# FFN tail and hand-over from output projection: more v2 staging slots, earlier centering of the first gate/up weights, residual adds on GpSimd, regrouped layer-norm statistics, split last store

A Trainium2 kernel in raw Bass for eight cores, reviewed for correctness before it was run.

## The reference

~~~python
import numpy as np
import jax
import jax.numpy as jnp
def _softmax(x, axis=-1):
    return jax.nn.softmax(x, axis=axis)
def _gelu(x):
    return jax.nn.gelu(x, approximate=True)
def _silu(x):
    return jax.nn.silu(x)
def _sigmoid(x):
    return jax.nn.sigmoid(x)
def _layernorm(x, axis=-1, eps=1e-5):
    m = jnp.mean(x, axis=axis, keepdims=True)
    v = jnp.var(x, axis=axis, keepdims=True)
    return (x - m) / jnp.sqrt(v + eps)
def _scatter_add(tgt, idx, src, axis=0):
    return tgt.at[idx].add(src)
def _segment_sum(src, seg, n):
    return jax.ops.segment_sum(src, seg, n)
kernel_name = 'mk_seq_postln_d1_jaxref_2048_bb01e1'
def setup_inputs(seed: int = 0):
    np.random.seed(seed)
    _w = jnp.asarray
    def _L0_attn_setup():
        import jax, jax.numpy as jnp
        import numpy as np
        D_MODEL = 2048
        N_HEADS = 16
        HEAD_DIM = D_MODEL // N_HEADS
        WINDOW = 256
        G = 16
        LN_EPS = 1e-05
        def _sparse_mask(T, dtype=jnp.float32):
            i = jnp.arange(T)[:, None]
            j = jnp.arange(T)[None, :]
            band = (j <= i) & (j >= i - WINDOW + 1)
            neg = jnp.array(-jnp.inf, dtype)
            mask = jnp.full((G + T, G + T), neg, dtype)
            mask = mask.at[:G, :].set(0.0)
            mask = mask.at[:, :G].set(0.0)
            mask = mask.at[G:, G:].set(jnp.where(band, jnp.array(0.0, dtype), neg))
            return mask
        key = jax.random.key(seed)
        ks = jax.random.split(key, 6)
        B, T, D = (2, 2048, D_MODEL)
        s = 1.0 / np.sqrt(D)
        return {'x': jax.random.normal(ks[0], (B, T, D), jnp.float32), 'global_tokens': jax.random.normal(ks[1], (1, G, D), jnp.float32) * 0.02, 'ln_scale': jnp.ones((D,), jnp.float32), 'ln_bias': jnp.zeros((D,), jnp.float32), 'Wq': jax.random.normal(ks[2], (D, D), jnp.float32) * s, 'Wk': jax.random.normal(ks[3], (D, D), jnp.float32) * s, 'Wv': jax.random.normal(ks[4], (D, D), jnp.float32) * s, 'Wo': jax.random.normal(ks[5], (D, D), jnp.float32) * s}
    _L0_attn_in = _L0_attn_setup()
    def _L0_ffn_setup():
        import jax, jax.numpy as jnp
        import numpy as np
        DIM = 2048
        HID = 5632
        ZERO_POINT = 128.0
        def _qlinear(x, wq, scale):
            W = (wq.astype(jnp.float32) - ZERO_POINT) * scale[:, None]
            return jnp.einsum('bsd,hd->bsh', x, W)
        key = jax.random.key(seed)
        ks = jax.random.split(key, 7)
        B, S = (4, 2048)
        sg = jax.random.uniform(ks[1], (HID,)) * (0.02 / np.sqrt(DIM)) + 0.0001
        su = jax.random.uniform(ks[3], (HID,)) * (0.02 / np.sqrt(DIM)) + 0.0001
        sd = jax.random.uniform(ks[5], (DIM,)) * (0.02 / np.sqrt(HID)) + 0.0001
        return {'x': jax.random.normal(ks[0], (B, S, DIM), dtype=jnp.float32), 'wq_gate': jax.random.randint(ks[2], (HID, DIM), 0, 256, dtype=jnp.int32), 's_gate': sg, 'wq_up': jax.random.randint(ks[4], (HID, DIM), 0, 256, dtype=jnp.int32), 's_up': su, 'wq_down': jax.random.randint(ks[6], (DIM, HID), 0, 256, dtype=jnp.int32), 's_down': sd}
    _L0_ffn_in = _L0_ffn_setup()
    _d = {
        "L0_attn_x": _L0_attn_in["x"],
        "L0_attn_global_tokens": _L0_attn_in["global_tokens"],
        "L0_attn_ln_scale": _L0_attn_in["ln_scale"],
        "L0_attn_ln_bias": _L0_attn_in["ln_bias"],
        "L0_attn_Wq": _L0_attn_in["Wq"],
        "L0_attn_Wk": _L0_attn_in["Wk"],
        "L0_attn_Wv": _L0_attn_in["Wv"],
        "L0_attn_Wo": _L0_attn_in["Wo"],
        "L0_ffn_wq_gate": _L0_ffn_in["wq_gate"],
        "L0_ffn_s_gate": _L0_ffn_in["s_gate"],
        "L0_ffn_wq_up": _L0_ffn_in["wq_up"],
        "L0_ffn_s_up": _L0_ffn_in["s_up"],
        "L0_ffn_wq_down": _L0_ffn_in["wq_down"],
        "L0_ffn_s_down": _L0_ffn_in["s_down"],
    }
    _x0 = _d["L0_attn_x"]
    _d["L0_attn_x"] = jax.random.normal(jax.random.fold_in(jax.random.key(seed), 1), (8, 2048, 2048), dtype=_x0.dtype)
    del _x0
    return _d
def reference(L0_attn_x, L0_attn_global_tokens, L0_attn_ln_scale, L0_attn_ln_bias, L0_attn_Wq, L0_attn_Wk, L0_attn_Wv, L0_attn_Wo, L0_ffn_wq_gate, L0_ffn_s_gate, L0_ffn_wq_up, L0_ffn_s_up, L0_ffn_wq_down, L0_ffn_s_down):
    def _L0_attn_ref(x, global_tokens, ln_scale, ln_bias, Wq, Wk, Wv, Wo):
        import jax, jax.numpy as jnp
        import numpy as np
        D_MODEL = 2048
        N_HEADS = 16
        HEAD_DIM = D_MODEL // N_HEADS
        WINDOW = 256
        G = 16
        LN_EPS = 1e-05
        def _sparse_mask(T, dtype=jnp.float32):
            i = jnp.arange(T)[:, None]
            j = jnp.arange(T)[None, :]
            band = (j <= i) & (j >= i - WINDOW + 1)
            neg = jnp.array(-jnp.inf, dtype)
            mask = jnp.full((G + T, G + T), neg, dtype)
            mask = mask.at[:G, :].set(0.0)
            mask = mask.at[:, :G].set(0.0)
            mask = mask.at[G:, G:].set(jnp.where(band, jnp.array(0.0, dtype), neg))
            return mask
        B, T, D = x.shape
        residual = x
        mu = jnp.mean(x, axis=-1, keepdims=True)
        var = jnp.mean(jnp.square(x - mu), axis=-1, keepdims=True)
        xn = (x - mu) * jax.lax.rsqrt(var + LN_EPS) * ln_scale + ln_bias
        g = jnp.broadcast_to(global_tokens, (B, G, D))
        xg = jnp.concatenate([g, xn], axis=1)
        def proj(W):
            return (xg @ W.T).reshape(B, G + T, N_HEADS, HEAD_DIM)
        Q, K, V = (proj(Wq), proj(Wk), proj(Wv))
        scale = HEAD_DIM ** (-0.5)
        scores = jnp.einsum('bqhd,bkhd->bhqk', Q, K) * scale
        scores = scores + _sparse_mask(T, scores.dtype)[None, None]
        attn = jax.nn.softmax(scores, axis=-1)
        out = jnp.einsum('bhqk,bkhd->bqhd', attn, V).reshape(B, G + T, D)
        out = out[:, G:] @ Wo.T
        return out + residual
    def _L0_ffn_ref(x, wq_gate, s_gate, wq_up, s_up, wq_down, s_down):
        import jax, jax.numpy as jnp
        import numpy as np
        DIM = 2048
        HID = 5632
        ZERO_POINT = 128.0
        def _qlinear(x, wq, scale):
            W = (wq.astype(jnp.float32) - ZERO_POINT) * scale[:, None]
            return jnp.einsum('bsd,hd->bsh', x, W)
        gate = _qlinear(x, wq_gate, s_gate)
        gate = jax.nn.silu(gate)
        up = _qlinear(x, wq_up, s_up)
        return _qlinear(gate * up, wq_down, s_down)
    x = L0_attn_x
    x = _layernorm(x + _L0_attn_ref(x, L0_attn_global_tokens, L0_attn_ln_scale, L0_attn_ln_bias, L0_attn_Wq, L0_attn_Wk, L0_attn_Wv, L0_attn_Wo), axis=-1)
    x = _layernorm(x + _L0_ffn_ref(x, L0_ffn_wq_gate, L0_ffn_s_gate, L0_ffn_wq_up, L0_ffn_s_up, L0_ffn_wq_down, L0_ffn_s_down), axis=-1)
    return x
~~~

## The kernel before

This version passed the check below.

~~~python
import numpy as np
import ml_dtypes
import concourse.bass as bass
import concourse.mybir as mybir
from concourse.bass_utils import run_bass_kernel_spmd
F32 = mybir.dt.float32
BF16 = mybir.dt.bfloat16
I32 = mybir.dt.int32
AX = mybir.AxisListType
AF = mybir.ActivationFunctionType
ALU = mybir.AluOpType
bfdt = ml_dtypes.bfloat16
D = 2048
T = 2048
NH = 16
HD = 128
G = 16
HID = 5632
NHB = HID // 128
NCK = NHB // 4
WIN = 256
NT = T // 128
NB = T // 512
ND = D // 128
EPS = 1e-5
QSCALE = float(HD) ** -0.5
NEG = -1.0e30
KB = 1024
SW = 400
class Sem:
    def __init__(self, nc, name):
        self.g = nc.semaphore(name)
        self.h = self.g.__enter__()
        self.n = 0
    @property
    def tok(self):
        return (self, self.n)
class Queues:
    def __init__(self, done):
        self.done = done
        self.q = {w: [] for w in ("pe", "dve", "act", "sp", "pool")}
        self.seen = {}
    def _need(self, who, toks):
        need = []
        for tk in toks:
            if tk is not None and tk[1] > self.seen.get((who, tk[0]), 0):
                self.seen[(who, tk[0])] = tk[1]
                need.append(tk)
        return need
    def op(self, who, fn, *toks, inc=True):
        need = self._need(who, toks)
        sem = self.done[who] if inc else None
        if sem is not None:
            sem.n += 1
        self.q[who].append((need, fn, sem, 1))
        return (sem, sem.n) if sem is not None else None
    def dma(self, who, sem, out, in_, *toks):
        need = self._need(who, toks)
        sem.n += 16
        self.q[who].append((need, lambda e: e.dma_start(out=out, in_=in_), sem, 16))
        return (sem, sem.n)
    def wait(self, who, *toks):
        self.q[who].append((self._need(who, toks), None, None, 0))
    def emit(self, blk):
        for who, put in (("pe", blk.tensor), ("dve", blk.vector), ("act", blk.scalar),
                         ("sp", blk.sync), ("pool", blk.gpsimd)):
            def body(e, items=self.q[who]):
                for need, fn, sem, k in items:
                    for s, n in need:
                        e.wait_ge(s.h, n)
                    if fn is not None:
                        ins = fn(e)
                        if sem is not None:
                            ins.then_inc(sem.h, k)
            put(body)
def build_nc():
    nc = bass.Bass("TRN2", target_bir_lowering=False)
    x_in = nc.dram_tensor("x", [T, D], F32, kind="ExternalInput").ap()
    g_in = nc.dram_tensor("g", [128, ND * G], F32, kind="ExternalInput").ap()
    lnw_in = nc.dram_tensor("lnw", [128, ND], F32, kind="ExternalInput").ap()
    lnb_in = nc.dram_tensor("lnb", [128, ND], F32, kind="ExternalInput").ap()
    wq_in = nc.dram_tensor("wq", [NH, 128, D], F32, kind="ExternalInput").ap()
    wk_in = nc.dram_tensor("wk", [NH, 128, D], F32, kind="ExternalInput").ap()
    wv_in = nc.dram_tensor("wv", [NH // 2, 128, ND * 256], F32, kind="ExternalInput").ap()
    wo_in = nc.dram_tensor("wo", [4, 128, ND * 512], F32, kind="ExternalInput").ap()
    wg_in = nc.dram_tensor("wg", [NHB, 128, D], I32, kind="ExternalInput").ap()
    wu_in = nc.dram_tensor("wu", [NHB, 128, D], I32, kind="ExternalInput").ap()
    wd_in = nc.dram_tensor("wd", [4, NCK, 128, 2048], I32, kind="ExternalInput").ap()
    sg_in = nc.dram_tensor("sgv", [128, NHB], F32, kind="ExternalInput").ap()
    su_in = nc.dram_tensor("suv", [128, NHB], F32, kind="ExternalInput").ap()
    sd_in = nc.dram_tensor("sdv", [128, D], F32, kind="ExternalInput").ap()
    id_in = nc.dram_tensor("ident", [128, 128], BF16, kind="ExternalInput").ap()
    mk_in = nc.dram_tensor("mask", [128, 256], F32, kind="ExternalInput").ap()
    out_dram = nc.dram_tensor("out", [T, D], F32, kind="ExternalOutput").ap()
    r2_dram = nc.dram_tensor("r2sp", [T, D], F32, kind="Internal").ap()
    ao_dram = nc.dram_tensor("aosp", [NH, 128, T], BF16, kind="Internal").ap()
    v2_dram = nc.dram_tensor("v2sp", [4, 8, 128, 512], F32, kind="Internal").ap()
    def sems(name, n):
        return [Sem(nc, "%s%d" % (name, i)) for i in range(n)]
    s_c = Sem(nc, "s_c")
    s_g = Sem(nc, "s_g")
    s_sd = Sem(nc, "s_sd")
    s_x = sems("s_x", 4)
    s_wqk = sems("s_wqk", 4)
    s_wv = Sem(nc, "s_wv")
    s_ao = sems("s_ao", 2)
    s_wos = sems("s_wos", 4)
    s_aob = sems("s_aob", 3)
    s_xr = sems("s_xr", 2)
    s_r2s = sems("s_r2s", 2)
    s_gu = sems("s_gu", 3)
    s_wd = sems("s_wd", 10)
    s_v2s = sems("s_v2s", 3)
    s_v2l = sems("s_v2l", 2)
    s_r2l = sems("s_r2l", 2)
    s_r2b = sems("s_r2b", 8)
    s_out = sems("s_out", 2)
    Q = Queues({"pe": Sem(nc, "s_pe"), "dve": Sem(nc, "s_dve"), "act": Sem(nc, "s_act"),
                "sp": None, "pool": None})
    op, dma = Q.op, Q.dma
    from contextlib import ExitStack
    outer = ExitStack()
    def sba(name, cols, dt):
        return outer.enter_context(nc.sbuf_tensor(name, [128, cols], dt))
    ident = sba("identt", 128, BF16)
    lnw = sba("lnwt", ND, F32)
    lnb = sba("lnbt", ND, F32)
    sgt = sba("sgtt", NHB, F32)
    sut = sba("sutt", NHB, F32)
    epsv = sba("epsvt", 1, F32)
    smt = sba("smt", 8 * 32, F32)
    pb = [outer.enter_context(nc.psum_tensor("pb%d" % i, [128, 512], F32)) for i in range(8)]
    base = (nc.sbuf_base + 63) // 64 * 64
    def at(name, cols, dt, off):
        return nc.alloc_sbuf_tensor_at(name, [128, cols], dt, offset=base + off)
    X2, HM, GU, WD, TP, SD = 0, 64 * KB, 152 * KB, 176 * KB, 192 * KB, 196 * KB
    xnfm = at("xnfmt", ND * T, BF16, X2)
    xt = [at("xt%d" % i, D, F32, HM + 8 * KB * i) for i in range(4)]
    n1 = [at("n1t%d" % i, D, BF16, HM + 32 * KB + 4 * KB * i) for i in range(8)]
    wqk = [at("wqkt%d" % i, D, BF16, HM + 64 * KB + 4 * KB * i) for i in range(4)]
    wvt = at("wvt", ND * 256, BF16, WD + 8 * KB)
    qb = [at("qbt%d" % i, T, BF16, GU + (16 - 16 * i) * KB) for i in range(2)]
    kb = [at("kbt%d" % i, T, BF16, GU + (20 - 16 * i) * KB) for i in range(2)]
    vb = [at("vbt%d" % i, NT * 256, BF16, (WD, GU + 8 * KB)[i]) for i in range(2)]
    A0 = HM + 80 * KB
    sm = [at("smx%d" % i, SW, F32, A0 + 1600 * i) for i in range(3)]
    pt = [at("ptt%d" % i, 512, BF16, A0 + 4800 + 1024 * i) for i in range(3)]
    A1 = TP
    pn = [at("pnt%d" % i, 512, BF16, A1 + 1024 * i) for i in range(3)]
    aostg = [at("aostg%d" % i, 512, BF16, A1 + 3072 + 1024 * i) for i in range(2)]
    vg = [at("vgt%d" % i, 256, BF16, A1 + 5120 + 512 * i) for i in range(2)]
    kg = [at("kgt%d" % i, G, BF16, A1 + 6144 + 64 * i) for i in range(2)]
    rsum = [at("rsumt%d" % i, 4, F32, A1 + 6272 + 32 * i) for i in range(3)]
    mask = at("maskt", 256, F32, A1 + 6400)
    g_fm = at("g_fmt", ND * G, BF16, A1 + 7424)
    xn2 = [at("xn2t%d" % p, ND * 1024, BF16, X2 + 32 * KB * p) for p in range(2)]
    hmid = at("hmidt", NHB * 1024, BF16, HM)
    woT = at("woTt", 4 * ND * 512, BF16, HM)
    aob = [at("aobt%d" % i, NH * 256, BF16, HM + 64 * KB + 8 * KB * i) for i in range(3)]
    gut = [(at("wgt%d" % i, D, BF16, GU + 8 * KB * i),
            at("wut%d" % i, D, BF16, GU + 8 * KB * i + 4 * KB)) for i in range(3)]
    n2t = [at("n2t%d" % i, D, BF16, GU + 16 * KB + 4 * KB * i) for i in range(2)]
    wdt = [at("wdt%d" % i, D, BF16, WD + 4 * KB * i) for i in range(4)]
    wdt += [at("wdx%d" % i, D, BF16, GU + 4 * KB * i) for i in range(6)]
    v1t = [at("v1t%d" % i, D, F32, WD + 8 * KB * i) for i in range(2)]
    silt = [at("silt%d" % i, 512, F32, TP + 2 * KB * i) for i in range(2)]
    sd_bc = at("sd_bct", D, F32, SD)
    v2st = [at("v2st%d" % i, 512, F32, X2 + 2 * KB * i) for i in range(3)]
    v2at = [at("v2at%d" % i, D, F32, X2 + 8 * KB * i) for i in range(2)]
    r2at = [at("r2at%d" % i, D, F32, X2 + 16 * KB + 8 * KB * i) for i in range(2)]
    v2bt = [at("v2bt%d" % i, D, F32, X2 + 8 * KB * i) for i in range(8)]
    def stat_slot(i):
        o = i * 32
        return dict(st=smt[:, o:o + 24], ag=smt[:, o + 24:o + 26], mean=smt[:, o + 24:o + 25],
                    var=smt[:, o + 25:o + 26], sq=smt[:, o + 26:o + 27],
                    rstd=smt[:, o + 27:o + 28], blk=lambda k: smt[:, o + 6 * k:o + 6 * k + 6])
    def rstd_of(sl, *toks):
        t1 = op("dve", lambda e: e.bn_aggr(sl["ag"], sl["st"]), *toks)
        t2 = op("act", lambda e: e.activation(sl["sq"], sl["var"], AF.Sqrt,
                                              bias=epsv[:, 0:1]), t1)
        return op("dve", lambda e: e.reciprocal(sl["rstd"], sl["sq"]), t2)
    def rstd_exp_ln(sl, *toks):
        t1 = op("dve", lambda e: e.bn_aggr(sl["ag"], sl["st"]), *toks)
        t2 = op("act", lambda e: e.activation(sl["sq"], sl["var"], AF.Ln, bias=epsv[:, 0:1]), t1,
                t_eps)
        return op("act", lambda e: e.activation(sl["rstd"], sl["sq"], AF.Exp, scale=-0.5), t2)
    for dst, src in [(ident, id_in), (lnw, lnw_in), (lnb, lnb_in), (mask, mk_in), (sgt, sg_in),
                     (sut, su_in)]:
        t_const = dma("act", s_c, dst[:, :], src[:, :])
    t_eps = op("dve", lambda e: e.memset(epsv[:, :], EPS))
    for b in pn + vg:
        t_zero = op("dve", lambda e, b=b: e.memset(b[:, :], 0.0))
    t_x1 = {}
    t_n1 = {}
    t_n1free = {}
    t_wqk = {}
    t_wqkfree = {}
    t_wv = {}
    t_wvfree = {}
    def load_x1(tt):
        t_x1[tt] = dma("sp", s_x[tt % 4], xt[tt % 4][:, :], x_in[tt * 128:(tt + 1) * 128, :],
                       t_n1.get(tt - 4))
    def wslot(h, q):
        return 2 * (h % 2) + q
    def load_wqk(h):
        for q, src in ((0, wk_in), (1, wq_in)):
            s = wslot(h, q)
            t_wqk[(h, q)] = dma("pool", s_wqk[s], wqk[s][:, :], src[h], t_wqkfree.get((h - 2, q)))
    def load_wv(j):
        t_wv[j] = dma("pool", s_wv, wvt[:, :], wv_in[j], t_wvfree.get(j - 1))
    for tt in range(4):
        load_x1(tt)
    t_g = dma("pool", s_g, g_fm[:, :], g_in[:, :])
    load_wqk(0)
    load_wv(0)
    load_wqk(1)
    bfree = {}
    def ln1_tile(tt):
        x = xt[tt % 4]
        sl = stat_slot(tt % 4)
        for e4 in range(4):
            t1 = op("dve", lambda e, e4=e4: e.bn_stats(sl["blk"](e4), x[:, e4 * 512:(e4 + 1) * 512]),
                    t_x1[tt])
        t2 = rstd_exp_ln(sl, t1)
        t_n1[tt] = op("dve", lambda e: e.tensor_scalar(
            n1[tt % 8][:, :], x[:, :], sl["mean"], sl["rstd"], ALU.subtract, ALU.mult),
            t2, t_n1free.get(tt - 8))
        if tt + 4 < NT:
            load_x1(tt + 4)
    t_xn = {}
    trb = {k: pb[k][:, :].bitcast(BF16) for k in (4, 6, 7)}
    def transpose_block(b):
        for c in range(ND):
            k = 6 + c % 2
            def f(e, c=c, k=k):
                for i in range(4):
                    ins = e.transpose(trb[k][:, i * 128:(i + 1) * 128],
                                      n1[(4 * b + i) % 8][:, c * 128:(c + 1) * 128], ident[:, :])
                return ins
            t1 = op("pe", f, t_const, t_n1[4 * b + 3], bfree.get(k))
            bfree[k] = t_xn[b] = op("act", lambda e, c=c, k=k: e.activation(
                xnfm[:, c * T + b * 512:c * T + (b + 1) * 512], trb[k][:, 0:512], AF.Identity,
                scale=lnw[:, c:c + 1], bias=lnb[:, c:c + 1]), t1)
        for i in range(4):
            t_n1free[4 * b + i] = t1
    t_kq = {}
    t_kg = {}
    t_v = {}
    t_vg = {}
    t_s = {}
    t_pv = {}
    npj = [0]
    def pj_bank():
        npj[0] += 1
        return (0, 1)[npj[0] % 2]
    def proj_kq(h, q, b):
        w = wqk[wslot(h, q)]
        bank = pj_bank()
        dst = (kb, qb)[q][h % 2]
        for dc in range(ND):
            t1 = op("pe", lambda e, dc=dc: e.matmul(
                pb[bank][:, :], w[:, dc * 128:(dc + 1) * 128],
                xnfm[:, dc * T + b * 512:dc * T + (b + 1) * 512],
                start=(dc == 0), stop=(dc == ND - 1)),
                t_wqk[(h, q)], t_xn[b], bfree.get(bank), inc=(dc == ND - 1))
            if dc < ND - 1:
                yield 2
        t_wqkfree[(h, q)] = t1
        bfree[bank] = t_kq[(h, q, b)] = op("act", lambda e: e.activation(
            dst[:, b * 512:(b + 1) * 512], pb[bank][:, :], AF.Copy,
            scale=QSCALE if q else 1.0), t1, t_s.get((h - 2, NT - 1)))
        yield 2
    def proj_kg(h):
        w = wqk[wslot(h, 0)]
        bank = pj_bank()
        def f(e):
            for dc in range(ND):
                ins = e.matmul(pb[bank][:, 0:G], w[:, dc * 128:(dc + 1) * 128],
                               g_fm[:, dc * G:(dc + 1) * G], start=(dc == 0), stop=(dc == ND - 1))
            return ins
        t1 = op("pe", f, t_wqk[(h, 0)], t_g, bfree.get(bank))
        t_wqkfree[(h, 0)] = t1
        bfree[bank] = t_kg[h] = op("act", lambda e: e.copy(kg[h % 2][:, :], pb[bank][:, 0:G]),
                                   t1, t_s.get((h - 2, NT - 1)))
        yield 2
    def proj_v(j, tt, who):
        bank = pj_bank()
        dst = vb[j % 2]
        for dc in range(ND):
            t1 = op("pe", lambda e, dc=dc: e.matmul(
                pb[bank][:, 0:256], xnfm[:, dc * T + tt * 128:dc * T + (tt + 1) * 128],
                wvt[:, dc * 256:(dc + 1) * 256], start=(dc == 0), stop=(dc == ND - 1)),
                t_wv[j], t_xn[tt // 4], bfree.get(bank), inc=(dc == ND - 1))
            if dc < ND - 1:
                yield 1
        t_wvfree[j] = t1
        out = dst[:, tt * 256:(tt + 1) * 256]
        if who == "act":
            t2 = op("act", lambda e: e.copy(out, pb[bank][:, 0:256]), t1,
                    t_pv.get((2 * j - 3, NT - 1)))
        else:
            t2 = op("dve", lambda e: e.tensor_copy(out, pb[bank][:, 0:256]), t1,
                    t_pv.get((2 * j - 3, NT - 1)))
        bfree[bank] = t_v[(j, tt)] = t2
        yield 1
    def proj_vg(j):
        bank = pj_bank()
        def f(e):
            for dc in range(ND):
                ins = e.matmul(pb[bank][0:G, 0:256], g_fm[:, dc * G:(dc + 1) * G],
                               wvt[:, dc * 256:(dc + 1) * 256], start=(dc == 0), stop=(dc == ND - 1))
            return ins
        t1 = op("pe", f, t_wv[j], t_g, bfree.get(bank))
        t_wvfree[j] = t1
        bfree[bank] = t_vg[j] = op("dve", lambda e: e.tensor_copy(vg[j % 2][0:G, :], pb[bank][0:G, 0:256]),
                                   t1, t_zero, t_pv.get((2 * j - 3, NT - 1)))
        yield 16
    t_exp = {}
    t_p = {}
    t_t = {}
    t_pt = {}
    t_ao = {}
    sfree = {}
    units = []
    def lo_of(t):
        return max(2 - t, 0) * 128
    def u_scores(u):
        h, t = units[u]
        lo, par, bank = lo_of(t), h % 2, 2 + u % 2
        def f(e):
            e.matmul(pb[bank][:, lo:384], qb[par][:, t * 128:(t + 1) * 128],
                     kb[par][:, (t - 2) * 128 + lo:(t + 1) * 128], start=True, stop=True)
            return e.matmul(pb[bank][:, 384:SW], qb[par][:, t * 128:(t + 1) * 128], kg[par][:, :],
                            start=True, stop=True)
        t1 = op("pe", f, t_kq[(h, 0, t // 4)], t_kq[(h, 1, t // 4)], t_kg[h], sfree.get(u - 2))
        t_s[(h, t)] = t1
        s, r = sm[u % 3], rsum[u % 3]
        if lo == 0:
            edge = pb[bank][:, :].rearrange("p (a k) -> p a k", a=2)[:, :, 0:128]
            mk = mask[:, :].rearrange("p (a k) -> p a k", a=2)
        else:
            edge = pb[bank][:, 256:384]
            mk = mask[:, 128:256]
        t2 = op("dve", lambda e: e.tensor_tensor(edge, edge, mk, ALU.add), t1, t_const)
        t3 = op("dve", lambda e: e.tensor_reduce(r[:, 0:1], pb[bank][:, lo:SW], AX.X, ALU.max,
                                                 negate=True), t2, t_exp.get(u - 3))
        sfree[u] = t_exp[u] = op("act", lambda e: e.activation(
            s[:, lo:SW], pb[bank][:, lo:SW], AF.Exp, bias=r[:, 0:1], scale=1.0,
            accum_out=r[:, 1:2]), t3, t_p.get(u - 3))
    def u_norm(u):
        h, t = units[u]
        lo = lo_of(t)
        s, r = sm[u % 3], rsum[u % 3]
        t1 = op("dve", lambda e: e.reciprocal(r[:, 2:3], r[:, 1:2]), t_exp[u])
        t_p[u] = op("dve", lambda e: e.tensor_scalar(
            pn[u % 3][:, lo:SW], s[:, lo:SW], r[:, 2:3], None, ALU.mult), t1, t_zero, t_t.get(u - 3))
    def u_trans(u):
        h, t = units[u]
        lo, k = lo_of(t), 4 if h == 0 else 4 + 2 * (u % 2)
        def f(e):
            for j in range(lo // 128, 4):
                ins = e.transpose(trb[k][:, j * 128:(j + 1) * 128],
                                  pn[u % 3][:, j * 128:(j + 1) * 128], ident[:, :])
            return ins
        t_t[u] = op("pe", f, t_p[u], bfree.get(k))
        bfree[k] = t_pt[u] = op("act", lambda e: e.copy(pt[u % 3][:, lo:512], trb[k][:, lo:512]),
                     t_t[u], t_pv.get(units[u - 3]) if u >= 3 else None)
    def u_pv(u):
        h, t = units[u]
        lo, j, o = lo_of(t), h // 2, (h % 2) * 128
        k = 5 if h == 0 else 5 + 2 * ((u // 4) % 2)
        def f(e):
            for c in range(lo // 128, 4):
                if c < 3:
                    kt = t - 2 + c
                    w = vb[j % 2][:, kt * 256 + o:kt * 256 + o + 128]
                else:
                    w = vg[j % 2][:, o:o + 128]
                ins = e.matmul(pb[k][:, (t % 4) * 128:(t % 4 + 1) * 128], w,
                               pt[u % 3][:, c * 128:(c + 1) * 128], start=(c == lo // 128), stop=(c == 3))
            return ins
        t_pv[(h, t)] = op("pe", f, t_pt[u], t_v[(j, t)], t_vg[j], bfree.get(k))
        if t % 4 == 3:
            b = (h * 4 + t // 4)
            bfree[k] = op("dve", lambda e: e.tensor_copy(aostg[b % 2][:, :], pb[k][:, :]),
                          t_pv[(h, t)], t_ao.get(b - 2))
            t_ao[b] = dma("sp", s_ao[b % 2], ao_dram[h][:, (t // 4) * 512:(t // 4 + 1) * 512],
                          aostg[b % 2][:, :], bfree[k])
    def draw(stream, weight):
        while weight > 0:
            w = next(stream, None)
            if w is None:
                return
            weight -= w
    def step(unit, stream, weight):
        u = None
        if unit is not None:
            units.append(unit)
            u = len(units) - 1
            u_scores(u)
            nstep[0] = u
        else:
            nstep[0] += 1
        n = nstep[0]
        if 0 <= n - 1 < len(units):
            u_norm(n - 1)
        draw(stream, weight / 3)
        if 0 <= n - 2 < len(units):
            u_trans(n - 2)
        draw(stream, weight / 3)
        if 0 <= n - 3 < len(units):
            u_pv(n - 3)
        draw(stream, weight / 3)
    nstep = [0]
    def chain(*gens):
        for g in gens:
            for w in g:
                yield w
    BIG = 1 << 30
    for tt in range(4):
        ln1_tile(tt)
    for b in range(NB):
        transpose_block(b)
        nxt = 4 * (b + 1)
        if b + 1 < NB:
            ln1_tile(nxt)
            ln1_tile(nxt + 1)
        if b == 0:
            draw(proj_vg(0), BIG)
            draw(proj_kg(0), BIG)
            draw(proj_kg(1), BIG)
        draw(proj_kq(0, 0, b), BIG)
        draw(proj_kq(0, 1, b), BIG)
        if b + 1 < NB:
            ln1_tile(nxt + 2)
        for i in range(4):
            draw(proj_v(0, 4 * b + i, "act"), BIG)
        if b + 1 < NB:
            ln1_tile(nxt + 3)
        st = chain(proj_kq(1, 0, b), proj_kq(1, 1, b))
        for i in range(4):
            step((0, 4 * b + i), st, 16)
        draw(st, BIG)
    t_xt_done = t_n1[NT - 1]
    t_n1_done = t_n1free[NT - 1]
    t_wo = [None] * 4
    def load_wo(i):
        sl, ch = i // 4, i % 4
        c0 = ch * ND * 128
        t_wo[sl] = dma("pool", s_wos[sl],
                       woT[:, sl * ND * 512 + c0:sl * ND * 512 + c0 + ND * 128],
                       wo_in[sl][:, c0:c0 + ND * 128], t_xt_done, t_n1_done)
    load_wv(1)
    load_wqk(2)
    nwo = 0
    for h in range(2, NH + 1):
        if h < NH:
            gens = []
            j = h // 2
            if h % 2 == 0:
                lo_v = 0 if h == 2 else 8
                gens += [proj_v(j, tt, "dve") for tt in range(lo_v, NT)] + [proj_vg(j)]
            gens += [proj_kg(h)] + [proj_kq(h, q, b) for q in range(2) for b in range(NB)]
            if h % 2 == 1 and j + 1 < NH // 2:
                gens += [proj_v(j + 1, tt, "dve") for tt in range(8)]
            st = chain(*gens)
            weight = 32 * 8 + (0 if h % 2 == 1 and j + 1 == NH // 2 else 16 * 8)
            if h == 2:
                weight += 16 * 8
        else:
            st = iter(())
            weight = 0
        for t in range(NT):
            step((h - 1, t), st, weight / NT)
            if t == 8 and h + 1 < NH:
                load_wqk(h + 1)
            if t == 8 and h % 2 == 0 and h // 2 + 1 < NH // 2:
                load_wv(h // 2 + 1)
            if t in (4, 12) and nwo < 16:
                load_wo(nwo)
                nwo += 1
        draw(st, BIG)
        t_proj_done = (Q.done["pe"], Q.done["pe"].n)
    for _ in range(3):
        step(None, iter(()), 0)
    t_attn_pe = (Q.done["pe"], Q.done["pe"].n)
    t_attn_dve = (Q.done["dve"], Q.done["dve"].n)
    t_attn_act = (Q.done["act"], Q.done["act"].n)
    t_aob = {}
    t_aofree = {}
    t_x = {}
    t_r2 = {}
    t_n2 = {}
    t_n2free = {}
    t_xn2 = {}
    def load_aob(b):
        t_aob[b] = dma("sp", s_aob[b % 3],
                       aob[b % 3][:, :].rearrange("p (h k) -> p h k", h=NH),
                       ao_dram[:, :, b * 256:(b + 1) * 256].rearrange("h p k -> p h k"),
                       t_aofree.get(b - 3), t_ao[4 * NH - 1], t_ao[4 * NH - 2],
                       t_proj_done, t_attn_pe if b == 2 else None)
    def load_x(tt):
        t_x[tt] = dma("sp", s_xr[tt % 2], v1t[tt % 2][:, :],
                      x_in[tt * 128:(tt + 1) * 128, :], t_r2.get(tt - 2),
                      t_proj_done, t_pv[(NH - 3, NT - 1)])
    trv = [trb[6], trb[7]]
    def transpose_tile(tt):
        p, tl = tt // 8, tt % 8
        for b in range(4):
            bank = 6 + b % 2
            def f(e, b=b, bank=bank):
                for k in range(4):
                    c = 4 * b + k
                    ins = e.transpose(trv[bank - 6][:, k * 128:(k + 1) * 128],
                                      n2t[tt % 2][:, c * 128:(c + 1) * 128], ident[:, :])
                return ins
            t1 = op("pe", f, t_n2[tt], bfree.get(bank))
            t_n2free[tt] = t1
            dst = xn2[p][:, :].rearrange("p (c k) -> p c k", c=ND)
            bfree[bank] = t_xn2[tt] = op(
                "act", lambda e, b=b, bank=bank: e.copy(
                    dst[:, 4 * b:4 * b + 4, tl * 128:(tl + 1) * 128],
                    trv[bank - 6][:, 0:512].rearrange("p (c k) -> p c k", c=4)), t1)
    load_x(0)
    load_x(1)
    for b in range(3):
        load_aob(b)
    t_sd = dma("sp", s_sd, sd_bc[:, :], sd_in[:, :], t_attn_pe, t_attn_dve, t_attn_act)
    def wo_tile(tt):
        b, half = tt // 2, tt % 2
        sl = stat_slot(tt % 2)
        v1 = v1t[tt % 2]
        for e4 in range(4):
            bank = (tt * 4 + e4) % 4
            def f(e, e4=e4, bank=bank):
                for hc in range(NH):
                    ins = e.matmul(pb[bank][:, :],
                                   aob[b % 3][:, hc * 256 + half * 128:hc * 256 + half * 128 + 128],
                                   woT[:, (e4 * ND + hc) * 512:(e4 * ND + hc + 1) * 512],
                                   start=(hc == 0), stop=(hc == NH - 1))
                return ins
            t1 = op("pe", f, t_aob[b], t_wo[e4], bfree.get(bank),
                        t_attn_dve, t_attn_act)
            part = v1[:, e4 * 512:(e4 + 1) * 512]
            t2 = op("dve", lambda e, part=part, bank=bank: e.scalar_tensor_tensor(
                part, part, 2.0, pb[bank][:, :], ALU.mult, ALU.add), t1, t_x[tt])
            bfree[bank] = t2
            t3 = op("dve", lambda e, part=part, e4=e4: e.bn_stats(sl["blk"](e4), part), t2)
            if e4 == 2 and tt > 0:
                transpose_tile(tt - 1)
        if half == 1:
            t_aofree[b] = t1
            if b + 3 < 8:
                load_aob(b + 3)
        t4 = rstd_of(sl, t3)
        n2 = n2t[tt % 2]
        t_n2[tt] = op("dve", lambda e: e.tensor_scalar(
            n2[:, :], v1[:, :], sl["mean"], sl["rstd"], ALU.subtract, ALU.mult),
            t4, t_n2free.get(tt - 2))
        t5 = op("dve", lambda e: e.tensor_scalar(
            v1[:, :], v1[:, :], sl["mean"], sl["rstd"], ALU.subtract, ALU.mult), t_n2[tt])
        t_r2[tt] = dma("sp", s_r2s[tt % 2], r2_dram[tt * 128:(tt + 1) * 128, :], v1[:, :], t5)
        if tt + 2 < NT:
            load_x(tt + 2)
        return t1
    for tt in range(NT):
        t_wo_done = wo_tile(tt)
    t_gul = {}
    t_guw = {}
    t_gu = {}
    t_h = {}
    sil_free = {}
    nsil = [0]
    def load_gu(p, hb, *toks):
        s = hb % 3
        dma("pool", s_gu[s], gut[s][0][:, :], wg_in[hb], t_attn_pe, *toks)
        t_gul[(p, hb)] = dma("pool", s_gu[s], gut[s][1][:, :], wu_in[hb])
    def center(tile, *toks):
        return op("dve", lambda e: e.tensor_scalar(tile[:, :], tile[:, :], -128.0, None,
                                                   ALU.add), *toks)
    def center_gu(p, hb):
        center(gut[hb % 3][0], t_gul[(p, hb)])
        t_guw[(p, hb)] = center(gut[hb % 3][1])
    ngrp = [0]
    def gate_up_block(p, hb):
        w = gut[hb % 3]
        for tc in range(2):
            banks = []
            for gu in range(2):
                bank = ngrp[0] % 6
                ngrp[0] += 1
                def f(e, gu=gu, bank=bank, tc=tc):
                    for dc in range(ND):
                        ins = e.matmul(pb[bank][:, :], w[gu][:, dc * 128:(dc + 1) * 128],
                                       xn2[p][:, dc * 1024 + tc * 512:dc * 1024 + tc * 512 + 512],
                                       start=(dc == 0), stop=(dc == ND - 1))
                    return ins
                t1 = op("pe", f, t_guw[(p, hb)], t_xn2[8 * p + 3], t_xn2[8 * p + 7],
                        bfree.get(bank))
                banks.append((bank, t1))
            s = nsil[0] % 2
            nsil[0] += 1
            (bg, tg), (bu, tu) = banks
            bfree[bg] = op("act", lambda e, bg=bg, s=s: e.activation(
                silt[s][:, :], pb[bg][:, :], AF.Silu, scale=sgt[:, hb:hb + 1]),
                tg, sil_free.get(s))
            hsl = hmid[:, hb * 1024 + tc * 512:hb * 1024 + (tc + 1) * 512]
            bfree[bu] = sil_free[s] = op("dve", lambda e, bu=bu, s=s, hsl=hsl: e.scalar_tensor_tensor(
                hsl, pb[bu][:, :], sut[:, hb:hb + 1], silt[s][:, :], ALU.mult, ALU.mult),
                tu, bfree[bg], t_wo_done if p == 0 else t_dn[(0, 4 * NCK - 1)])
        t_gu[(p, hb)] = t1
        t_h[p] = bfree[bu]
        if hb + 3 < NHB:
            load_gu(p, hb + 3, t1)
        if (p, hb + 2) in t_gul and (p, hb + 2) not in t_guw:
            center_gu(p, hb + 2)
    def gate_up(p, hook):
        for hb in range(NHB):
            hook(hb)
            gate_up_block(p, hb)
    t_wdl = {}
    t_wdw = {}
    t_dn = {}
    def nwd(p):
        return 4 if p == 0 else 10
    def load_wd(p, k, *toks):
        b = k % nwd(p)
        t_wdl[(p, k)] = dma("pool", s_wd[b], wdt[b][:, :], wd_in[k // NCK, k % NCK], *toks)
    def center_wd(p, k):
        t_wdw[(p, k)] = center(wdt[k % nwd(p)], t_wdl[(p, k)])
    def down_mm(p, k, ti, first, last, *toks):
        def f(e):
            for j in range(4):
                hb = (k % NCK) * 4 + j
                ins = e.matmul(pb[ti][:, :],
                               hmid[:, hb * 1024 + ti * 128:hb * 1024 + (ti + 1) * 128],
                               wdt[k % nwd(p)][:, j * 512:(j + 1) * 512],
                               start=(first and j == 0), stop=(last and j == 3))
            return ins
        return op("pe", f, t_wdw[(p, k)], *toks)
    def after_chunk(p, k, t1, tail_hook):
        t_dn[(p, k)] = t1
        n = nwd(p)
        if k + n < 4 * NCK:
            load_wd(p, k + n, t1)
        tail_hook(k)
        if k + 2 < 4 * NCK:
            center_wd(p, k + 2)
    t_v2s = {}
    nv = [0]
    def down_a(hook):
        for k in range(4 * NCK):
            e4, ck = k // NCK, k % NCK
            for ti in range(8):
                t1 = down_mm(0, k, ti, ck == 0, ck == NCK - 1, t_h[0],
                             bfree.get(ti) if ck == 0 else None)
                if ck == NCK - 1:
                    s = nv[0] % 3
                    nv[0] += 1
                    bfree[ti] = op("dve", lambda e, s=s, ti=ti, e4=e4: e.tensor_tensor(
                        v2st[s][:, :], pb[ti][:, :], sd_bc[:, e4 * 512:(e4 + 1) * 512], ALU.mult),
                        t1, t_sd, t_gu[(0, NHB - 1)], s_v2s[s].tok)
                    t_v2s[(e4, ti)] = dma("sp", s_v2s[s], v2_dram[e4, ti], v2st[s][:, :],
                                          bfree[ti])
            after_chunk(0, k, t1, hook)
    t_lnld = {}
    t_lnst = {}
    def ln3_load(ti):
        s = ti % 2
        last = [t_v2s[(e, j)] for e in range(3, 4) for j in range(8)] if ti < 2 else []
        a = dma("sp", s_v2l[s], v2at[s][:, :].rearrange("p (e k) -> p e k", e=4),
                v2_dram[:, ti].rearrange("e p k -> p e k"),
                t_v2s[(0, ti)], t_v2s[(1, ti)], t_v2s[(2, ti)], t_v2s[(3, ti)],
                t_lnst.get(ti - 2), *last)
        b = dma("sp", s_r2l[s], r2at[s][:, :], r2_dram[ti * 128:(ti + 1) * 128, :],
                t_r2[ti], t_lnst.get(ti - 2))
        t_lnld[ti] = (a, b)
    def ln3_tile(ti):
        s = ti % 2
        sl = stat_slot(s)
        v = v2at[s]
        t1 = op("dve", lambda e: e.tensor_tensor(v[:, :], v[:, :], r2at[s][:, :], ALU.add),
                *t_lnld[ti])
        for e4 in range(4):
            t2 = op("dve", lambda e, e4=e4: e.bn_stats(sl["blk"](e4), v[:, e4 * 512:(e4 + 1) * 512]),
                    t1)
        t3 = rstd_of(sl, t2)
        t4 = op("dve", lambda e: e.tensor_scalar(v[:, :], v[:, :], sl["mean"], sl["rstd"],
                                                 ALU.subtract, ALU.mult), t3)
        t_lnst[ti] = dma("sp", s_out[s], out_dram[ti * 128:(ti + 1) * 128, :], v[:, :], t4)
    def down_b():
        t_res = {}
        for ti in range(8):
            t_res[ti] = dma("sp", s_r2b[ti], v2bt[ti][:, :],
                            r2_dram[(8 + ti) * 128:(9 + ti) * 128, :],
                            t_r2[8 + ti], t_gu[(1, NHB - 1)], t_lnst[6], t_lnst[7])
        t_st = {}
        def evac(e4, ti, t1):
            s = ti % 2
            vs = v2bt[ti][:, e4 * 512:(e4 + 1) * 512]
            sl = stat_slot(ti)
            bfree[ti] = op("dve", lambda e: e.tensor_tensor(
                silt[s][:, :], pb[ti][:, :], sd_bc[:, e4 * 512:(e4 + 1) * 512], ALU.mult),
                t1, sil_free.get(s))
            t2 = op("dve", lambda e: e.tensor_tensor(vs, vs, silt[s][:, :], ALU.add),
                    bfree[ti], t_res[ti])
            sil_free[s] = t2
            t_st[ti] = op("dve", lambda e: e.bn_stats(sl["blk"](e4), vs), t2)
        def finish_tile(ti):
            sl = stat_slot(ti)
            v = v2bt[ti]
            t3 = rstd_of(sl, t_st[ti])
            t4 = op("dve", lambda e: e.tensor_scalar(v[:, :], v[:, :], sl["mean"], sl["rstd"],
                                                     ALU.subtract, ALU.mult), t3)
            dma("sp", s_out[ti % 2], out_dram[(8 + ti) * 128:(9 + ti) * 128, :], v[:, :], t4)
        none = lambda k: None
        for k in range(3 * NCK + 1):
            e4, ck = k // NCK, k % NCK
            for ti in range(8):
                t1 = down_mm(1, k, ti, ck == 0, ck == NCK - 1, t_h[1],
                             bfree.get(ti) if ck == 0 else None)
                if ck == NCK - 1:
                    evac(e4, ti, t1)
            after_chunk(1, k, t1, none)
        for k in range(3 * NCK + 3, 4 * NCK):
            center_wd(1, k)
        for ti in range(8):
            for k in range(3 * NCK + 1, 4 * NCK):
                t1 = down_mm(1, k, ti, False, k == 4 * NCK - 1)
            evac(3, ti, t1)
            finish_tile(ti)
    load_gu(0, 0)
    load_gu(0, 1)
    center_gu(0, 0)
    center_gu(0, 1)
    def hook_a(hb):
        if hb == 1:
            transpose_tile(NT - 1)
            load_gu(0, 2, t_n2free[NT - 1], t_n2free[NT - 2])
            center_gu(0, 2)
        if hb == NHB - 1:
            for k in range(4):
                load_wd(0, k, t_r2[NT - 1], t_r2[NT - 2])
            center_wd(0, 0)
            center_wd(0, 1)
    gate_up(0, hook_a)
    def hook_d(k):
        if k == 4 * NCK - 10:
            for hb in range(3):
                load_gu(1, hb, t_gu[(0, NHB - 1)])
        if k == 4 * NCK - 3:
            center_gu(1, 0)
            center_gu(1, 1)
    down_a(hook_d)
    ln3_load(0)
    ln3_load(1)
    def hook_b(hb):
        if hb >= 3 and hb % 5 == 3 and hb // 5 < 8:
            ti = hb // 5
            ln3_tile(ti)
            if ti + 2 < 8:
                ln3_load(ti + 2)
        if hb == NHB - 1:
            for k in range(4):
                load_wd(1, k, t_dn[(0, 4 * NCK - 1)])
    gate_up(1, hook_b)
    for k in range(4, 10):
        load_wd(1, k, t_gu[(1, NHB - 1)])
    center_wd(1, 0)
    center_wd(1, 1)
    down_b()
    Q.wait("sp", *[s.tok for s in s_out])
    with nc.Block() as blk:
        Q.emit(blk)
    outer.close()
    return nc
def host_prepare(L0_attn_x, L0_attn_global_tokens, L0_attn_ln_scale, L0_attn_ln_bias,
                 L0_attn_Wq, L0_attn_Wk, L0_attn_Wv, L0_attn_Wo,
                 L0_ffn_wq_gate, L0_ffn_s_gate, L0_ffn_wq_up, L0_ffn_s_up,
                 L0_ffn_wq_down, L0_ffn_s_down):
    ac = np.ascontiguousarray
    x = np.asarray(L0_attn_x, dtype=np.float32)
    g = ac(np.asarray(L0_attn_global_tokens, np.float32).reshape(G, ND, 128)
           .transpose(2, 1, 0).reshape(128, ND * G))
    lnw = ac(np.asarray(L0_attn_ln_scale, np.float32).reshape(ND, 128).T)
    lnb = ac(np.asarray(L0_attn_ln_bias, np.float32).reshape(ND, 128).T)
    def warr(w, nslice, csz):
        return ac(np.asarray(w, np.float32).T.reshape(ND, 128, nslice, csz)
                  .transpose(2, 1, 0, 3).reshape(nslice, 128, ND * csz))
    def warr_i(w, nslice, csz):
        return ac(np.asarray(w, np.int32).T.reshape(ND, 128, nslice, csz)
                  .transpose(2, 1, 0, 3).reshape(nslice, 128, ND * csz).astype(np.int32))
    wq = warr(L0_attn_Wq, NH, HD)
    wk = warr(L0_attn_Wk, NH, HD)
    wv = warr(L0_attn_Wv, NH // 2, 256)
    wo = warr(L0_attn_Wo, 4, 512)
    wg = warr_i(L0_ffn_wq_gate, NHB, 128)
    wu = warr_i(L0_ffn_wq_up, NHB, 128)
    wd = ac(np.asarray(L0_ffn_wq_down, np.int32).T.reshape(NCK, 4, 128, 4, 512)
            .transpose(3, 0, 2, 1, 4).reshape(4, NCK, 128, 2048))
    sg = ac(np.asarray(L0_ffn_s_gate, np.float32).reshape(NHB, 128).T)
    su = ac(np.asarray(L0_ffn_s_up, np.float32).reshape(NHB, 128).T)
    sd = ac(np.broadcast_to(np.asarray(L0_ffn_s_down, np.float32).reshape(1, D), (128, D)))
    ident = np.eye(128, dtype=bfdt)
    row = np.arange(128)[:, None]
    col = np.arange(128)[None, :]
    mask = np.concatenate([np.where(col > row, 0.0, NEG), np.where(col <= row, 0.0, NEG)],
                          axis=1).astype(np.float32)
    shared = dict(g=g, lnw=lnw, lnb=lnb, wq=wq, wk=wk, wv=wv, wo=wo,
                  wg=wg, wu=wu, wd=wd, sgv=sg, suv=su, sdv=sd,
                  ident=ident, mask=mask)
    in_maps = []
    for core in range(8):
        m = dict(shared)
        m["x"] = ac(x[core])
        in_maps.append(m)
    return in_maps
_NC_CACHE = {}
def kernel(**inputs):
    in_maps = host_prepare(**inputs)
    if "nc" not in _NC_CACHE:
        _NC_CACHE["nc"] = build_nc()
    nc = _NC_CACHE["nc"]
    res = run_bass_kernel_spmd(nc, in_maps, core_ids=list(range(8)))
    out = np.stack([np.asarray(res.results[i]["out"]) for i in range(8)], axis=0)
    return out.astype(np.float32)
~~~

## The change

The change takes work off VectorE where it delays TensorE. The first two gate/up weight blocks are centred inside the output-projection loop, and the first down pass stages its results in eight slots instead of three. In the second down pass the residual adds of the first three column quarters move to GpSimd under a new semaphore, and the `bn_stats` of the first two run two chunks into the next quarter. The last output tile is normalised and stored in four pieces over two DMA queues to shorten the kernel's tail.

~~~diff
--- before.py
+++ after.py
@@ -109,15 +109,15 @@
     s_xr = sems("s_xr", 2)
     s_r2s = sems("s_r2s", 2)
     s_gu = sems("s_gu", 3)
     s_wd = sems("s_wd", 10)
-    s_v2s = sems("s_v2s", 3)
+    s_v2s = sems("s_v2s", 8)
     s_v2l = sems("s_v2l", 2)
     s_r2l = sems("s_r2l", 2)
     s_r2b = sems("s_r2b", 8)
     s_out = sems("s_out", 2)
     Q = Queues({"pe": Sem(nc, "s_pe"), "dve": Sem(nc, "s_dve"), "act": Sem(nc, "s_act"),
-                "sp": None, "pool": None})
+                "sp": None, "pool": Sem(nc, "s_pool")})
     op, dma = Q.op, Q.dma
     from contextlib import ExitStack
     outer = ExitStack()
     def sba(name, cols, dt):
@@ -164,9 +164,9 @@
     wdt += [at("wdx%d" % i, D, BF16, GU + 4 * KB * i) for i in range(6)]
     v1t = [at("v1t%d" % i, D, F32, WD + 8 * KB * i) for i in range(2)]
     silt = [at("silt%d" % i, 512, F32, TP + 2 * KB * i) for i in range(2)]
     sd_bc = at("sd_bct", D, F32, SD)
-    v2st = [at("v2st%d" % i, 512, F32, X2 + 2 * KB * i) for i in range(3)]
+    v2st = [at("v2st%d" % i, 512, F32, X2 + 2 * KB * i) for i in range(8)]
     v2at = [at("v2at%d" % i, D, F32, X2 + 8 * KB * i) for i in range(2)]
     r2at = [at("r2at%d" % i, D, F32, X2 + 16 * KB + 8 * KB * i) for i in range(2)]
     v2bt = [at("v2bt%d" % i, D, F32, X2 + 8 * KB * i) for i in range(8)]
     def stat_slot(i):
@@ -485,8 +485,24 @@
         step(None, iter(()), 0)
     t_attn_pe = (Q.done["pe"], Q.done["pe"].n)
     t_attn_dve = (Q.done["dve"], Q.done["dve"].n)
     t_attn_act = (Q.done["act"], Q.done["act"].n)
+    t_gul = {}
+    t_guw = {}
+    t_gu = {}
+    t_h = {}
+    sil_free = {}
+    nsil = [0]
+    def load_gu(p, hb, *toks):
+        s = hb % 3
+        dma("pool", s_gu[s], gut[s][0][:, :], wg_in[hb], t_attn_pe, *toks)
+        t_gul[(p, hb)] = dma("pool", s_gu[s], gut[s][1][:, :], wu_in[hb])
+    def center(tile, *toks):
+        return op("dve", lambda e: e.tensor_scalar(tile[:, :], tile[:, :], -128.0, None,
+                                                   ALU.add), *toks)
+    def center_gu(p, hb):
+        center(gut[hb % 3][0], t_gul[(p, hb)])
+        t_guw[(p, hb)] = center(gut[hb % 3][1])
     t_aob = {}
     t_aofree = {}
     t_x = {}
     t_r2 = {}
@@ -562,26 +578,14 @@
         t_r2[tt] = dma("sp", s_r2s[tt % 2], r2_dram[tt * 128:(tt + 1) * 128, :], v1[:, :], t5)
         if tt + 2 < NT:
             load_x(tt + 2)
         return t1
+    load_gu(0, 0)
+    load_gu(0, 1)
     for tt in range(NT):
         t_wo_done = wo_tile(tt)
-    t_gul = {}
-    t_guw = {}
-    t_gu = {}
-    t_h = {}
-    sil_free = {}
-    nsil = [0]
-    def load_gu(p, hb, *toks):
-        s = hb % 3
-        dma("pool", s_gu[s], gut[s][0][:, :], wg_in[hb], t_attn_pe, *toks)
-        t_gul[(p, hb)] = dma("pool", s_gu[s], gut[s][1][:, :], wu_in[hb])
-    def center(tile, *toks):
-        return op("dve", lambda e: e.tensor_scalar(tile[:, :], tile[:, :], -128.0, None,
-                                                   ALU.add), *toks)
-    def center_gu(p, hb):
-        center(gut[hb % 3][0], t_gul[(p, hb)])
-        t_guw[(p, hb)] = center(gut[hb % 3][1])
+        if tt in (10, 11):
+            center_gu(0, tt - 10)
     ngrp = [0]
     def gate_up_block(p, hb):
         w = gut[hb % 3]
         for tc in range(2):
@@ -654,9 +658,9 @@
             for ti in range(8):
                 t1 = down_mm(0, k, ti, ck == 0, ck == NCK - 1, t_h[0],
                              bfree.get(ti) if ck == 0 else None)
                 if ck == NCK - 1:
-                    s = nv[0] % 3
+                    s = nv[0] % 8
                     nv[0] += 1
                     bfree[ti] = op("dve", lambda e, s=s, ti=ti, e4=e4: e.tensor_tensor(
                         v2st[s][:, :], pb[ti][:, :], sd_bc[:, e4 * 512:(e4 + 1) * 512], ALU.mult),
                         t1, t_sd, t_gu[(0, NHB - 1)], s_v2s[s].tok)
@@ -694,26 +698,34 @@
             t_res[ti] = dma("sp", s_r2b[ti], v2bt[ti][:, :],
                             r2_dram[(8 + ti) * 128:(9 + ti) * 128, :],
                             t_r2[8 + ti], t_gu[(1, NHB - 1)], t_lnst[6], t_lnst[7])
         t_st = {}
+        t_add = {}
         def evac(e4, ti, t1):
             s = ti % 2
             vs = v2bt[ti][:, e4 * 512:(e4 + 1) * 512]
-            sl = stat_slot(ti)
             bfree[ti] = op("dve", lambda e: e.tensor_tensor(
                 silt[s][:, :], pb[ti][:, :], sd_bc[:, e4 * 512:(e4 + 1) * 512], ALU.mult),
                 t1, sil_free.get(s))
-            t2 = op("dve", lambda e: e.tensor_tensor(vs, vs, silt[s][:, :], ALU.add),
-                    bfree[ti], t_res[ti])
-            sil_free[s] = t2
-            t_st[ti] = op("dve", lambda e: e.bn_stats(sl["blk"](e4), vs), t2)
+            who = "pool" if e4 < 3 else "dve"
+            t_add[ti] = sil_free[s] = op(who, lambda e: e.tensor_tensor(vs, vs, silt[s][:, :], ALU.add),
+                                         bfree[ti], t_res[ti])
+        def stats(e4, ti):
+            sl = stat_slot(ti)
+            t_st[ti] = op("dve", lambda e: e.bn_stats(
+                sl["blk"](e4), v2bt[ti][:, e4 * 512:(e4 + 1) * 512]), t_add[ti])
         def finish_tile(ti):
             sl = stat_slot(ti)
             v = v2bt[ti]
             t3 = rstd_of(sl, t_st[ti])
-            t4 = op("dve", lambda e: e.tensor_scalar(v[:, :], v[:, :], sl["mean"], sl["rstd"],
-                                                     ALU.subtract, ALU.mult), t3)
-            dma("sp", s_out[ti % 2], out_dram[(8 + ti) * 128:(9 + ti) * 128, :], v[:, :], t4)
+            n = 4 if ti == 7 else 1
+            w = D // n
+            for q in range(n):
+                part = v[:, q * w:(q + 1) * w]
+                t4 = op("dve", lambda e, part=part: e.tensor_scalar(
+                    part, part, sl["mean"], sl["rstd"], ALU.subtract, ALU.mult), t3)
+                dma(("sp", "act")[q % 2], s_out[(ti + q) % 2],
+                    out_dram[(8 + ti) * 128:(9 + ti) * 128, q * w:(q + 1) * w], part, t4)
         none = lambda k: None
         for k in range(3 * NCK + 1):
             e4, ck = k // NCK, k % NCK
             for ti in range(8):
@@ -721,19 +733,21 @@
                              bfree.get(ti) if ck == 0 else None)
                 if ck == NCK - 1:
                     evac(e4, ti, t1)
             after_chunk(1, k, t1, none)
+            if ck == 1 and e4 > 0:
+                for ti in range(8):
+                    stats(e4 - 1, ti)
+        for ti in range(8):
+            stats(2, ti)
         for k in range(3 * NCK + 3, 4 * NCK):
             center_wd(1, k)
         for ti in range(8):
             for k in range(3 * NCK + 1, 4 * NCK):
                 t1 = down_mm(1, k, ti, False, k == 4 * NCK - 1)
             evac(3, ti, t1)
+            stats(3, ti)
             finish_tile(ti)
-    load_gu(0, 0)
-    load_gu(0, 1)
-    center_gu(0, 0)
-    center_gu(0, 1)
     def hook_a(hb):
         if hb == 1:
             transpose_tile(NT - 1)
             load_gu(0, 2, t_n2free[NT - 1], t_n2free[NT - 2])
~~~

## The check

The check is the build for the chip, then a run in the instruction-level simulator with its race detector on. The run must end, and the outputs must be finite and agree with the reference within bounds. The ways it can end:

A. it passes
B. a data race: two accesses to the same memory (SBUF, PSUM or DRAM) that nothing orders, a PSUM bank conflict among them
C. a semaphore race: a wait that different increments can meet, or an increment or clear that is not ordered with a wait and can change what the wait sees
D. deadlock or hang: instructions wait on each other for ever, whether the build finds the cycle, the simulator stops, or the run times out
E. NaN or inf turns up in an output or on the way
F. wrong values: finite, but they differ from the reference by more than the check allows
G. a read of memory that was never written or still holds another tile's data, or an access out of bounds
H. the build refuses the kernel: no space, an operand or instruction that the hardware rules do not allow, or a check of the builder such as low-precision accumulation
I. the chip stops the program with an error

## The review, before the run

**Ordering that the early centering used to give.** This is the riskiest part. `center_gu(0, 0)` used to follow every `wo_tile`, so the PE wait on `t_guw[(0, 0)]` implied that all output-projection DVE work was done. Now it covers only tiles up to 10, so each other dependency needs its own token.
- PSUM banks 0–3: `bfree[bank] = t2` from `wo_tile`, and the gate matmul waits `bfree.get(bank)`. Banks 4 and 5 were last used in attention and are covered by `bfree` and by `t_attn_dve, t_attn_act`.
- `xn2[0]`: PE waits `t_xn2[8 * p + 3], t_xn2[8 * p + 7]`.
- `hmid` over `woT`/`aob`: the DVE write waits `t_wo_done`.
- `silt` over `pn`/`aostg`: ACT waits the gate matmul. PE passed `t_aob` before that, and `t_aob` was issued after the last two `t_ao`.
- Tile 15's transpose waits `t_n2[tt]`, and `gut[2]`, which shares bytes with `n2t`, still waits `t_n2free` for tiles 14 and 15.

**Early loads.** `gut[0]` and `gut[1]` are GU+0..16 KB; `n2t` is GU+16..24 KB, so they are disjoint. The old tenants `qb[1]`, `kb[1]`, `vb[1]` are finished at `t_attn_pe`. `wo_tile` puts nothing on the pool queue, so the DMA order there is unchanged.

**v2 staging.** Eight slots of 2 KB fill X2+0..16 KB, which is `v2at[0]` and `v2at[1]`; `r2at` starts at 16 KB.
- With `% 8` the slot equals `ti`. Each of the 8 semaphores reaches 64, and `s_v2s[s].tok` leaves one DMA in flight per semaphore.
- `ln3_load(0)` waits all eight `t_v2s[(3, j)]`, now the final value of every slot.
- The first write over `xn2[0]` waits `t_gu[(0, NHB-1)]`.

**GpSimd adds.** Operands are `v2bt` and `silt`, both fp32 in SBUF; PSUM is read only by DVE. That respects the Trainium skill's "PSUM — Partial Sum Buffer" page, which bars GpSimd from PSUM.
- RAW: the add waits `bfree[ti]` (the DVE multiply) and `t_res[ti]`.
- WAR on `silt[s]`: the next multiply waits `sil_free[s]`, now a pool token.
- At `e4 == 3` the add is on DVE, with its own `t_res[ti]` wait.
- `Sem(nc, "s_pool")` is present, so `op("pool", …)` returns a token. There are 24 increments, and every waited value is at most 24.

**Statistics.** `stats(e4 - 1)` runs at chunk 1 of quarters 1 and 2, giving blocks 0 and 1.
- The main loop ends at k=33 (`e4=3`, `ck=0`), so block 2 comes from the explicit loop after it. Block 3 follows `evac(3, ti, t1)`. All four blocks are written before `bn_aggr`.
- `t_add[ti]` still holds quarter `e4-1`'s token when used.
- DVE has waited every pool add before `finish_tile` rewrites the tile.

**Deadlock.** Pool now mixes DMAs and adds. Every token comes from an operation created earlier, and every queue runs in that order, so no cycle can form. For example, the quarter-0 adds (k=10) sit before `load_wd(1, 20)`, while chunks 11–19 are already queued.

**Last tile.** Pieces q=0 and 2 go through SP to `s_out[1]`; q=1 and 3 go through ACT to `s_out[0]`.
- The pieces are disjoint 512-column slices, each waiting its own `t4`.
- Earlier `s_out` waits (value 64) precede these increments through `t_res` → add → `t4`.
- The final SP wait uses the full count: `s_out[0]` is 4+4+2 DMAs = 160, and `s_out[1]` is 4+3+2 = 144. Only all the increments together can meet it.

**Closures, shapes, numerics.** `part=part` is bound; `e4`, `ti`, `s`, `vs` are locals of each call. The arithmetic and its order per element are unchanged, still fp32. There are about 64 semaphores, against the 256 on the core, of which some are reserved.

**Least trusted place.** `s_out` is fed by two issuing queues, and `silt` is handed from DVE to GpSimd and back. Both close by the tokens above.

Chances: A 91%, B 3%, C 2%, D 1%, E 0.5%, F 1%, G 0.5%, H 1%, I 0%.
Forecast: A.

## The result

The version passed the check. It also gave the right result on a Trainium2 chip.

## Which parts matter

Each of these was run through the same check:

- the change without its part at lines 113 to 119 (from `s_v2s = sems("s_v2s", 3)`) of the kernel before: was refused by the build ("IndexError: list index out of range /   line 836, in kernel: _NC_CACHE["nc"] = build_nc() /   line 768, in build_nc: down_a(hook_d)")

## Why

The check passed, so what follows explains why it holds. The single partial run is treated at the end.

**Early centering.** `load_gu(0, 0)` and `load_gu(0, 1)` write GU+0 to 16 KB, where `qb[1]`, `kb[1]` and `vb[1]` lived. PE is their last reader, and `load_gu` waits `t_attn_pe`. `n2t` starts at GU+16 KB, so the projection loop does not touch these bytes. `wo_tile` puts nothing on the pool queue, so moving the two calls leaves the DMA order there as it was; only the centering moves.

After the move, `t_guw[(0, 0)]` no longer implies that the later tiles' VectorE work is done. Other tokens carry that:
- banks: `bfree.get(bank)`
- `xn2`: `t_xn2[8 * p + 3], t_xn2[8 * p + 7]`
- `hmid` over `woT` and `aob`: `t_wo_done`

Loading and centering block 2 equally early would have been a slip, because `gut[2]` shares bytes with `n2t` (not run). Its load still waits `t_n2free` of tiles 14 and 15.

**Eight staging slots.** Each quarter evacuates eight tiles, so `nv[0] % 8` equals `ti`. Each of the eight semaphores gets four DMAs, 64 in all, and `s_v2s[s].tok` lets a slot be written again only after its last store has landed.

The slots now cover X2+0 to 16 KB, which is both `v2at` tiles. `ln3_load` for `ti < 2` waits all eight stores of quarter 3. The wait issued on the SP queue for tile 0 also protects slots 4 to 7, because `_need` drops tile 1's tokens, which that queue has already waited for. Dropping the list would leave tile 0's load waiting for slot 0's store alone among the stores of quarter 3 (not run).

**Adds on GpSimd.** The add waits `bfree[ti]` (the multiply) and `t_res[ti]` (the residual load). Its token becomes `sil_free[s]`, so the next multiply into `silt[s]` waits for it, and `t_add[ti]`, so `bn_stats` waits for it too. There are 3 × 8 = 24 increments.

The sharpest trap is in `Queues`. With `"pool": None`, `op` returns `None`, and `_need` skips `None` tokens. The add would then run with nothing waiting for it, and these helpers would raise no error (not run alone).

**Statistics.** NCK is 11 and the main loop runs k = 0 to 33. `ck == 1` with `e4 > 0` falls at k = 12 and k = 23, giving blocks 0 and 1. Block 2 comes from the loop after it and block 3 from `stats(3, ti)`. At k = 12 `t_add` still holds quarter 0's tokens, since the next `evac` is at k = 21. Without the explicit `stats(2, ti)` loop, `bn_aggr` would take a block left from an earlier layer norm in slots 0 to 3, and memory that was never written in slots 4 to 7 (not run).

**Split store.** The four 512-column slices are disjoint and each waits its own `t4`. Counting all stores gives 160 on `s_out[0]` and 144 on `s_out[1]`. The final SP wait takes both totals, ACT's two stores included.

**What the runs decide.** Leaving out lines 113 to 119 removed both the longer `s_v2s` and the pool semaphore. The build stopped in `down_a(hook_d)` with "IndexError: list index out of range". The fourth evacuation of the first quarter (k = 10, `ti` = 3) asks for `s_v2s[3]` in a list of three. So the list must be at least as long as the modulus.

That build stopped before `down_b()`, so it says nothing about the pool semaphore. The early centering, the moved adds and the split store were not tested apart.

## On a chip

This version also gave the right result on a Trainium2 chip, so agreement there is shown, though one reported result does not cover every timing. A simulator pass alone would leave open real timing between engines: the Trainium skill's "SBUF — State Buffer" page says VectorE and GpSimd can block each other on a shared port, which bears on the speed of the moved adds.

## The review in hindsight

The forecast was right. The step that decided it was asking what the later position of `center_gu(0, 0)` had implied for free, and then finding a separate token for each dependency: banks, `xn2`, `hmid`, `silt`, `n2t`. The counts for `s_v2s`, the pool adds, the `bn_stats` blocks and `s_out` are correct.

Two smaller things were left thin. The review notes that `Sem(nc, "s_pool")` is present, but does not say that without it `op` returns `None` and `_need` drops the token silently, which is why that line carries so much.

It also passes over the rule that successive GpSimd instructions are not a barrier between its cores. That is harmless here, because each add reads and writes the same partitions, and its `silt` operand is written by VectorE and waited for.

## What to carry to other kernels

When an operation moves earlier, list what its old position ordered by accident and find a token for each item. When work moves to an engine that only issued DMAs before, check that the engine has a completion semaphore and that the helper does not quietly drop an empty token. When a ring grows, change the buffers, the semaphores and the modulus together: the run with the shorter semaphore list was refused by the build with an IndexError. Then recheck which later buffers the added slots overlap.
